# A change to a kernel

A Trainium2 kernel in raw Bass. Each change is traced through the code before it is run; then its result is given, and at the end why.

## The inputs

From the reference program:

~~~python
kernel_name = 'mk_early_fusion_d2_tok_img256_r4_790c99'
~~~

The reference program's inputs, by name, type and shape:

~~~text
x: float32 [64, 64, 64, 4]
txt: float32 [64, 32, 64]
L0_tok_W: float32 [128, 4]
L0_tok_b: float32 [128]
L0_attn_Win: float32 [64, 64]
L0_attn_bin_: float32 [64]
L0_attn_Wout: float32 [64, 64]
L0_attn_bout: float32 [64]
L0_attn_A: float32 [4, 64, 64]
L0_attn_Bm: float32 [4, 64, 64]
L0_attn_Cm: float32 [4, 64, 64]
L0_attn_Dm: float32 [4, 64, 64]
L0_ffn_gate_w: float32 [64, 16]
L0_ffn_gate_b: float32 [16]
L0_ffn_w1: float32 [16, 64, 128]
L0_ffn_b1: float32 [16, 128]
L0_ffn_w2: float32 [16, 128, 64]
L0_ffn_b2: float32 [16, 64]
L0_ffn_gamma: float32 [64]
L0_ffn_beta: float32 [64]
L1_attn_Wq: float32 [64, 512]
L1_attn_bq: float32 [512]
L1_attn_Wk: float32 [64, 512]
L1_attn_bk: float32 [512]
L1_attn_Wv: float32 [64, 512]
L1_attn_bv: float32 [512]
L1_attn_Wu: float32 [512, 64]
L1_attn_bu: float32 [64]
L1_ffn_U_i: float32 [64, 64]
L1_ffn_V_i: float32 [64, 64]
L1_ffn_b_i: float32 [64]
L1_ffn_U_f: float32 [64, 64]
L1_ffn_V_f: float32 [64, 64]
L1_ffn_b_f: float32 [64]
L1_ffn_U_c: float32 [64, 64]
L1_ffn_V_c: float32 [64, 64]
L1_ffn_b_c: float32 [64]
L1_ffn_U_o: float32 [64, 64]
L1_ffn_V_o: float32 [64, 64]
L1_ffn_b_o: float32 [64]
~~~

## The kernel

This version passes the check below. Parts that the changes do not touch are left out, as marked.

~~~python
from contextlib import ExitStack
import concourse.bass as bass
from concourse import mybir
F32 = mybir.dt.float32
F32R = mybir.dt.float32r
BF16 = mybir.dt.bfloat16
ALU = mybir.AluOpType
ACT = mybir.ActivationFunctionType
AX_X = mybir.AxisListType.X
def early_fusion(nc, x, txt, tok_W, tok_b, Win, bin_, Wout, bout, A, Bm, Cm, Dm,
                 gate_w, gate_b, w1, b1, w2, b2, gamma, beta,
                 Wq, bq, Wk, bk, Wv, bv, Wu, bu,
                 U_i, V_i, b_i, U_c, V_c, b_c, U_o, V_o, b_o, out):
    NB, TX, D, NF = x.shape
    TT = txt.shape[1]
    T = TX + TT
    NM = T // 2
    NK = NM // 2
# ... lines 19 to 21 left out
    E, _, F = w1.shape
    NH = Wq.shape[1] // D
    NP = NH // 2
    EPS = 1e-5
    NEG = -1e30
    CH = 8
    NC = NM // CH
    KC = 4
    NJ = NK // KC
    QM = 4
    NQ = NM // QM
    RB = 32
    NR = T // RB
    GA = 16
# ... lines 36 to 38 left out
    with ExitStack() as ctx:
        def sb(name, shape, dt=F32):
            return ctx.enter_context(nc.sbuf_tensor(name, shape, dt))
# ... lines 42 to 45 left out
        UT = sb("UT", [128, NK, 2, D])
        UF = sb("UF", [128, NK, 128])
        Y1 = sb("Y1", [128, NM * D])
        Y2 = sb("Y2", [128, NM * D])
        XC = sb("XC", [128, NM * D])
        BIG = sb("BIG", [128, 32 * D * NF])
# ... lines 52 to 54 left out
        ident = sb("ident", [128, 128])
# ... lines 56 to 75 left out
        st = sb("st", [128, 4, NM])
# ... lines 77 to 81 left out
        w2s = sb("w2s", [F, E, D])
        b2f = sb("b2f", [3 * E, 2, D])
        b2p = sb("b2p", [3 * E, 3, 2 * D], BF16)
        gs = sb("gs", [128, 8, NM])
        sel = sb("sel", [64 + 3 * E, E, F], BF16)
        rev = sb("rev", [128, E])
# ... lines 88 to 93 stand in the diff
        b3 = sb("b3", [128, 3, NP])
        MMs = sb("MMs", [128, 2, 2, D])
        Wus = sb("Wus", [128, NP, D])
        NPt = sb("NPt", [128, NP, D])
        bus = sb("bus", [128, 1])
        am = sb("am", [128, 3, 4, 2 * GA])
# ... lines 100 to 102 left out
        def S(name):
            if name not in sems:
                sems[name] = sem(name)
            return sems[name]
        PS = ctx.enter_context(nc.psum_tensor("PS", [128, 8, 512], F32))
# ... lines 108 to 110 left out
        GP = UF[:, :, :].rearrange("p k c -> p (k c)").bitcast(BF16)
        PSb = PS[:, :, :].bitcast(BF16)
        MO = BIG[:, 0:2 * 512]
# ... lines 114 to 116 left out
        CW = 1024
        Xcen, Xsqr, Xnrm = [t[:, 0:512].rearrange("p (m d) -> p m d", d=D) for t in (XC, Y2, Y1)]
        AO = XD
        XA = BIG[:, 2048:2048 + TOK]
        XAb = XA.rearrange("p (b t) -> p b t", t=T)
        XAc = XA.rearrange("p (b c k a s) -> p c k a s b", c=NC, k=4, a=2, s=2)
# ... lines 123 to 129 stand in the diff
        G3 = 3 * HN
        Tb = LS[:, 0:2 * G3].rearrange("p (a c) -> p a c", a=2)
        TC = LS[:, 2 * G3:2 * G3 + HN]
        Cb = LS[:, 7 * HN:9 * HN].rearrange("p (a c) -> p a c", a=2)
        HC = LS[:, 9 * HN:10 * HN]
        HB = LS[:, 10 * HN:14 * HN].rearrange("p (a c) -> p a c", a=4)
        Ysum = Y1[:, 0:512].rearrange("p (m d) -> p m d", d=D)
        Ygam = Y1[:, 512:1024].rearrange("p (m d) -> p m d", d=D)
        Ynrm = Y1[:, 1024:1536].rearrange("p (m d) -> p m d", d=D)
        Ycen = XC[:, 2048:3072].rearrange("p (r m d) -> p r m d", r=2, d=D)
        Ysqr = Y2[:, 2048:3072].rearrange("p (r m d) -> p r m d", r=2, d=D)
        Xr = BIG[:, :].rearrange("p (m c) -> p m c", c=D * NF)
# ... lines 142 to 145 left out
        def ssm_scale(pool, l, j):
            n = l * NJ + j
            sj = slice(j * KC * 2, (j + 1) * KC * 2)
            pool.wait_ge(S("s_v"), n + 1)
            pool.tensor_tensor(st[:, 3, sj], st[:, 2, sj], mhalf[:, 0:KC * 2], ALU.pow).then_inc(S("s_r"), 1)
            pool.wait_ge(S("s_r"), n + 1)
            pool.tensor_tensor(ssm_cols(UT, j).rearrange("p (a d) -> p a d", d=D),
                               XC[:, j * 512:j * 512 + 512].rearrange("p (a d) -> p a d", d=D),
                               st[:, 3, sj].unsqueeze(2).to_broadcast([128, KC * 2, D]), ALU.mult).then_inc(S("s_un"), 1)
        def ssm_cols(t, j):
            return t[:, j * KC:(j + 1) * KC, :, :].rearrange("p k h d -> p (k h d)")
        def ln_dve(dve, p, src, ready, order=range(NC), between=None):
            def front(i, c):
# ... lines 159 to 161 left out
                dve.tensor_reduce(st[:, 0, sc], src[:, sc, :], AX_X, ALU.add).then_inc(S("ln_s"), 1)
                dve.wait_ge(S("ln_s"), n)
                dve.scalar_tensor_tensor(XC[:, c * 512:c * 512 + 512].rearrange("p (a d) -> p a d", d=D),
                                         st[:, 0, sc].unsqueeze(2).to_broadcast([128, CH, D]), -1.0 / D, src[:, sc, :],
                                         ALU.mult, ALU.add).then_inc(S("ln_c"), 1)
            def back(i, c):
# ... lines 168 to 170 left out
                dve.tensor_reduce(st[:, 2, sc], Y2[:, c * 512:c * 512 + 512].rearrange("p (a d) -> p a d", d=D),
                                  AX_X, ALU.add).then_inc(S("ln_v0"), 1)
                dve.wait_ge(S("ln_v0"), n)
                dve.tensor_scalar(st[:, 2, sc], st[:, 2, sc], 1.0 / D, EPS, ALU.mult, ALU.add).then_inc(S("ln_v"), 1)
# ... lines 175 to 187 left out
        def ln_pool(pool, p, dst, order=range(NC)):
# ... lines 189 to 192 left out
                pool.tensor_tensor(st[:, 3, sc], st[:, 2, sc], mhalf[:, 0:CH], ALU.pow).then_inc(S("ln_r"), 1)
# ... lines 194 to 196 left out
        def ln_no(j, r):
            return 2 * NC + 2 * j + r + 1
        def ln_last(c):
            return 4 * NC + c + 1
        def ln_part(r):
            return slice(r * CH, (r + 1) * CH)
# ... lines 203 to 215 left out
        def xs_pe(pe, lnp, after):
            for c in range(NC):
                pe.wait_ge(S("ln_o"), lnp * NC + c + 1)
                if c >= 2:
                    pe.wait_ge(S("xs_l"), 2 * (c - 1))
# ... lines 221 to 227 left out
        def xs_act(act, after):
            for c in range(NC):
                act.wait_ge(S("xs_tp"), c + 1)
                for a in range(2):
                    act.activation(XDp()[0:64, 4 * c:4 * c + 4, a, :], bank4(4 + c % 2)[64 * a:64 * a + 64], ACT.Copy).then_inc(S("xs_h"), 1)
                after(c)
        def xs_dve(dve, after):
            for c in range(NC):
                for a in range(2):
                    dve.wait_ge(S("xs_h"), 2 * c + a + 1)
                    dve.tensor_copy(XDp()[64:128, 4 * c:4 * c + 4, a, :], bank4(4 + c % 2)[64 * a:64 * a + 64]).then_inc(S("xs_l"), 1)
# ... lines 239 to 245 left out
        UNITS = []
        for r in range(NR):
            for g in range(NB // GA):
                for v in range(1 << r):
                    n = GA >> r
                    UNITS.append((r, r * (NB // GA) + g, GA * g + n * v, n, RB * (r + 1), v == 0, v == (1 << r) - 1))
        JOBS = [0]
# ... lines 253 to 258 stand in the diff
            return 128 if un[0] < 2 else un[4]
        def scores(un):
# ... lines 261 to 267 stand in the diff
            return stat_a(u, k).unsqueeze(3).to_broadcast([128, 2, UNITS[u][3], UNITS[u][4]])
        def next_u(u, us):
            r, G, v = UNITS[u][0], UNITS[u][1], u - first_unit(UNITS[u][1])
            if G + 1 >= NG or first_unit(G + 1) not in us:
                return ()
            return ((0, 1), (v,), ((), (0,), (1,), ())[v] if r == 2 else ())[r]
        block = ctx.enter_context(nc.Block())
        @block.sync
        def _(sp):
# ... lines 277 to 287 left out
            for s in range(2):
                r = slice(64 * s, 64 * s + 64)
# ... lines 290 to 292 left out
            sp.dma_start(binr[:, :], bin_.rearrange("(a n) -> a n", a=1).to_broadcast([128, D])).then_inc(S("ld_bd"), 16)
            sp.dma_start(boutr[:, :], bout.rearrange("(a n) -> a n", a=1).to_broadcast([128, D])).then_inc(S("ld_bd"), 16)
# ... lines 295 to 312 left out
            for t, v, n in ((gbr, gate_b, E), (gam, gamma, D), (bet, beta, D)):
                sp.dma_start(t[:, :], v.rearrange("(a n) -> a n", a=1).to_broadcast([128, n])).then_inc(S("ld_moe"), 16)
            ov = out.rearrange("b (m s) d -> s b m d", s=2)
            with sp.Fori(0, T // 4) as i:
                sp.wait_ge(S("l_out"), 2 * i + 2)
                for h in range(2):
                    sp.dma_start(ov[h, :, bass.ds(2 * i, 2), :], X[64 * h:64 * h + 64, bass.ds(2 * i, 2), :]).then_inc(S("st"), 16)
            sp.wait_ge(S("st"), 16 * 2 * (T // 4))
        @block.gpsimd
        def _(pool):
            done = {}
            def seq(ins, name):
                done[name] = done.get(name, 0) + 1
                ins.then_inc(S(name), 1)
                pool.wait_ge(S(name), done[name])
            seq(pool.memset(bds[:, :, :], 0.0), "bds0")
            seq(pool.memset(ident[:, :], 0.0), "id0")
            seq(pool.affine_select(out=ident[:, :], in_=ident[:, :], compare_op=ALU.not_equal, fill=1.0,
                               base=0, pattern=[[-1, 128]], channel_multiplier=1), "ident")
            seq(pool.memset(o128[:, :], 1.0 / HD), "cst")
            seq(pool.memset(cD[:, :], 1.0 / D), "cst")
            seq(pool.memset(mhalf[:, :], -0.5), "cst")
            seq(pool.memset(WB[:, :, :], 0.0), "cst")
            seq(pool.memset(lnab[:, :, 0], 1.0 / D), "cst")
            seq(pool.memset(lnab[:, :, 1], EPS), "cst")
            seq(pool.memset(lnab[:, L - 1, 0:1], (1.0 + EPS) / D), "cst")
            seq(pool.memset(lnab[:, L - 1, 1:2], EPS * EPS), "cst")
            seq(pool.tensor_copy(identb[:, :], ident[:, :]), "identb")
            seq(pool.memset(sel[:, :, :], 0.0), "sel")
            for g in range(3):
                for r in range(2):
                    seq(pool.affine_select(out=sel[:, :, :], in_=sel[:, :, :], compare_op=ALU.not_equal, fill=1.0,
                                       base=-E * g - 64 * r, pattern=[[-1, E], [0, F]], channel_multiplier=1), "sel")
            seq(pool.memset(mask[:, :], 0.0), "mask")
            seq(pool.memset(valid[:, :], 1.0), "mask")
            for h in range(NP):
                r = slice(RB * h, RB * h + RB)
                seq(pool.affine_select(out=mask[r, :], in_=mask[r, :], compare_op=ALU.is_gt, fill=NEG, base=0,
# ... lines 351 to 356 stand in the diff
            ln_pool(pool, 0, lambda c: halves(X)[:, c % (NC // 2) * CH:(c % (NC // 2) + 1) * CH, c // (NC // 2), :], order=FOLD)
            pool.wait_ge(S("ld_at"), 16 * 8)
            pool.wait_ge(S("ld_ls"), 16 * 12)
            for t, f in ((b3[:, :, :], 1.0 / D), (U3[:, 0:3:2, :], 0.5), (V3[:, 0:3:2, :], 0.25), (V3[:, 1, :], 0.5)):
                seq(pool.tensor_scalar(t, t, f, None, ALU.mult), "wsc")
            pool.wait_ge(S("ld_moe"), 16 * 8)
            seq(pool.memset(b2p[:, :, D:2 * D], 0.0), "b2z")
            for i in range(3):
                seq(pool.tensor_copy(b2p[:, i, 0:D], b2f[:, i % 2, :]), "b2c")
                if i < 2:
                    seq(pool.tensor_tensor(b2f[:, (i + 1) % 2, :], b2f[:, i % 2, :], b2p[:, i, 0:D], ALU.subtract), "b2c")
            pool.wait_ge(S("ln_c"), NC)
            pool.wait_ge(S("ld_bd"), 16 * 8)
            pool.tensor_tensor(H[:, :, :], H[:, :, :], boutr[:, :].unsqueeze(1).to_broadcast([128, NM, D]), ALU.add).then_inc(S("hb"), 1)
            with pool.Fori(0, L) as l:
                for j in range(NJ):
                    ssm_scale(pool, l, j)
            ln_pool(pool, 1, lambda c: X[:, c * CH:(c + 1) * CH, :])
            pool.wait_ge(S("ln_c"), 2 * NC)
            pool.tensor_tensor(H[:, :, :], H[:, :, :], bet[:, :].unsqueeze(1).to_broadcast([128, NM, D]), ALU.add).then_inc(S("hb"), 1)
# ... lines 377 to 398 stand in the diff
            pool.wait_ge(S("ones"), 1)
            def norm(c):
                pool.wait_ge(S("ln_v"), ln_last(c))
                pool.tensor_tensor(st[:, 3, 0:CH], st[:, 2, 0:CH], mhalf[:, 0:CH], ALU.pow).then_inc(S("ln_r"), 1)
                pool.wait_ge(S("ln_r"), ln_last(c))
                pool.tensor_tensor(Xnrm, Xcen, st[:, 3, 0:CH].unsqueeze(2).to_broadcast([128, CH, D]), ALU.mult).then_inc(S("ln_o"), 1)
            norm(0)
            pool.wait_ge(S("ln_o"), ln_last(0))
            pool.wait_ge(S("ao_tp"), NQ)
# ... lines 408 to 412 left out
        def _(act):
# ... lines 414 to 417 left out
            def power(i):
                act.wait_ge(S("p_kry"), i + 1)
                nxt = (Am if i == 0 else (Am2 if i % 2 else Am))
                act.activation(nxt[:, 1, :, :], PS[0:D, 1, 0:L * D].rearrange("p (l m) -> p l m", l=L), ACT.Copy).then_inc(S("p_at"), 1)
            power(0)
# ... lines 423 to 429 left out
            for j in range(NJ):
                act.wait_ge(S("w_tp"), j + 1)
                act.activation(UF[:, j * KC:(j + 1) * KC, :], bank4(4 + j % 2), ACT.Copy).then_inc(S("w_x"), 1)
            for j in range(NJ):
                act.wait_ge(S("s_tp"), j + 1)
                act.activation(UF[:, j * KC:(j + 1) * KC, :], bank4(4 + j % 2), ACT.Copy).then_inc(S("s_uf"), 1)
# ... lines 436 to 458 left out
            for h in range(2):
# ... lines 460 to 462 left out
                act.activation(NPt[r, :, :], PS[r, 6 + h, 2 * D:(2 + NP) * D].rearrange("p (c d) -> p c d", d=D), ACT.Copy).then_inc(S("NPt"), 1)
# ... lines 464 to 468 left out
            def square(j, r):
                act.wait_ge(S("ln_c"), ln_no(j, r))
                act.activation(Ysqr[:, r, :, :], Ycen[:, r, :, :], ACT.Square).then_inc(S("ln_q"), 1)
            def turned(j, a):
                if a == 0:
                    act.wait_ge(S("xs_tp"), NC + j + 1)
                r = slice(64 * a, 64 * a + 64)
                act.activation(XAc[0:64, j, :, a, :, :], PS[r, 7, :].rearrange("p (k s b) -> p k s b", k=4, s=2),
                               ACT.Identity, bias=1.0).then_inc(S("xs_h"), 1)
            def experts(i, first=False):
                for qq in range(2):
                    for e in range(E):
# ... lines 481 to 485 left out
                        if e == 1 and not (first and qq == 0):
                            act.wait_ge(S("m_d"), i * 2 * E + qq * E + 4)
                            act.activation(MO[:, (1 - qq) * 512:(2 - qq) * 512], PS[:, 6, :], ACT.Copy).then_inc(S("m_mo"), 1)
# ... lines 489 to 492 left out
                        if not first and e % 2:
                            if P in (7, 12):
                                square(i - 1, (P - 7) // 5)
                            if P == 14:
                                turned(i - 1, 0)
                                turned(i - 1, 1)
            experts(0, first=True)
            for i in range(1, NC):
# ... lines 501 to 510 stand in the diff
                    act.wait_ge(S("a_s"), first_unit(G - 1))
                act.activation(Ub[G % 2][:, :, 2 * half, :], PS[:, 6, :].rearrange("p (b i) -> p b i", i=RB), ACT.Copy).then_inc(S("u_ev0"), 1)
            def z_out(u):
                r, G, b0, n, w = UNITS[u][0:5]
                o = b0 % GA
                for k in range(n // 4):
# ... lines 517 to 520 left out
                    if G >= 2:
                        act.wait_ge(S("a_o"), G - 1)
                    act.activation(Zs[G % 2][:, o + k:o + n:n // 4, :], PS[:, 4, :].rearrange("p (x c) -> p x c", x=4),
                                   ACT.Copy).then_inc(S("z_ev0"), 1)
            def attend(us):
                for half in range(2):
                    u_out(UNITS[us[0]][1], half)
                for x in range(us[0], us[-1] + DRAIN + 2):
                    if x in us:
                        act.wait_ge(S("a_sub"), x + 1)
                        act.activation(probs(x), probs(x), ACT.Exp).then_inc(S("a_e"), 1)
                    if x - 4 in us and UNITS[x - 4][6]:
                        r, G, b0 = UNITS[x - 4][0:3]
                        b0 = b0 // GA * GA
                        act.wait_ge(S("a_o"), G + 1)
                        act.activation(AO[:, :].rearrange("p (t b) -> p b t", b=NB)[:, b0:b0 + GA, RB * r:RB * r + RB],
                                       PS[:, 6, :].rearrange("p (b i) -> p b i", i=RB), ACT.Identity, bias=bus[:, 0:1]).then_inc(S("o_ev"), 1)
                    if x in us and 0 in next_u(x, us):
                        u_out(UNITS[x][1] + 1, 0)
                    if x - 2 in us:
                        u, W = x - 2, rows(UNITS[x - 2])
                        act.wait_ge(S("a_t"), u + 1)
                        if u >= 2:
                            act.wait_ge(S("a_z"), JOBS[u - 1])
                        act.activation(PT[0:W, u % 2, :, :, :], PS[0:W, 2:4, :].rearrange("p a (x c) -> p a x c", x=4), ACT.Copy).then_inc(S("pt_ev"), 1)
                    if x - 3 in us:
# ... lines 547 to 552 stand in the diff
                act.activation(Xsqr, Xcen, ACT.Square).then_inc(S("ln_q"), 1)
            def copy_x(c, k):
                act.wait_ge(S("x_tp"), 2 * c + k + 1)
                act.activation(XF[0:D, bass.ds(c * CW + k * 512, 512)], PS[0:D, k, :], ACT.Copy).then_inc(S("x_f"), 1)
            def gates(c, u):
                t = 2 * CH * c + u
# ... lines 559 to 584 left out
        def _(dve):
            dve.wait_ge(S("ident"), 1)
            for h in range(2):
                dve.tensor_copy(ii[64 * h:64 * h + 64, :], ident[64 * h:64 * h + 64, 64 * h:64 * h + 64]).then_inc(S("ii"), 1)
# ... lines 589 to 745 left out
            def settle(j, k):
                def step(*ks):
                    return k in ks
                if step(0, 1, 2, 3):
                    q, odd = k // 2, k % 2
                    ps = PS[:, 7, :].rearrange("p (m a d) -> p m a d", a=2, d=D)[:, :, odd, :]
                    y = Ysum[:, q * QM:(q + 1) * QM, :]
                    if odd:
                        dve.wait_ge(S("mo_y"), 4 * j + k)
                        dve.tensor_tensor(y, ps, y, ALU.add).then_inc(S("mo_y"), 1)
                    else:
                        dve.wait_ge(S("mo_tp"), 2 * j + q + 1)
                        dve.tensor_tensor(y, ps, X[:, bass.ds(j * CH + q * QM, QM), :], ALU.add).then_inc(S("mo_y"), 1)
                if step(8):
                    dve.wait_ge(S("f_g"), j + 1)
                    h = H[:, bass.ds(j * CH, CH), :]
                    dve.tensor_tensor(h, h, Ygam, ALU.add).then_inc(S("f_h"), 1)
                    dve.wait_ge(S("f_h"), j + 1)
                r = 0 if k < 8 else 1
                src = H[:, bass.ds(j * CH, CH), :] if r else Ysum
                if step(4, 9):
                    if not r:
                        dve.wait_ge(S("mo_y"), 4 * j + 4)
                    dve.tensor_reduce(st[:, 0, ln_part(r)], src, AX_X, ALU.add).then_inc(S("ln_s"), 1)
                if step(5, 10):
                    dve.wait_ge(S("ln_s"), ln_no(j, r))
                    dve.scalar_tensor_tensor(Ycen[:, r, :, :], st[:, 0, ln_part(r)].unsqueeze(2).to_broadcast([128, CH, D]), -1.0 / D,
                                             src, ALU.mult, ALU.add).then_inc(S("ln_c"), 1)
                if step(6, 11):
                    dve.wait_ge(S("ln_q"), ln_no(j, r))
                    dve.tensor_reduce(st[:, 2, ln_part(r)], Ysqr[:, r, :, :], AX_X, ALU.add).then_inc(S("ln_v0"), 1)
                if step(7, 12):
                    dve.wait_ge(S("ln_v0"), ln_no(j, r))
                    dve.tensor_scalar(st[:, 2, ln_part(r)], st[:, 2, ln_part(r)], 1.0 / D, EPS, ALU.mult, ALU.add).then_inc(S("ln_v"), 1)
                if step(13, 14):
                    a = k - 13
                    r = slice(64 * a, 64 * a + 64)
                    dve.wait_ge(S("xs_h"), 2 * (NC + j) + a + 1)
                    dve.tensor_scalar(XAc[64:128, j, :, a, :, :], PS[r, 7, :].rearrange("p (k s b) -> p k s b", k=4, s=2),
                                      1.0, None, ALU.add).then_inc(S("xs_l"), 1)
            SETTLE = {2: (0, 1), 4: (2, 3), 5: (4,), 6: (5,), 7: (6, 7), 9: (8,), 10: (9,), 11: (10,), 12: (11, 12), 15: (13, 14)}
            def experts(i, first=False):
                for qq in range(2):
                    for e in range(E):
# ... lines 790 to 793 left out
                        dve.tensor_tensor(Hb[:, e % 4, :], PS[:, 4 + e % 2, :], Rb[:, e % 4, :], ALU.mult).then_inc(S("m_h"), 1)
# ... lines 795 to 798 left out
                            gate(1, step - 1)
                        if not first and e % 2:
                            for k in SETTLE.get(step // 2, ()):
                                settle(i - 1, k)
            experts(0, first=True)
# ... lines 804 to 820 stand in the diff
                    dve.wait_ge(S("a_s"), first_unit(G - 1))
                dve.tensor_copy(Ub[G % 2][:, :, 2 * half + 1, :], PS[:, 7, :].rearrange("p (b i) -> p b i", i=RB)).then_inc(S("u_ev1"), 1)
            def z_out(u):
                r, G, b0, n, w = UNITS[u][0:5]
                o = b0 % GA
                for k in range(n // 4):
# ... lines 827 to 830 left out
                    if G >= 2:
                        dve.wait_ge(S("a_o"), G - 1)
                    dve.tensor_copy(Zs[G % 2][:, o + k:o + n:n // 4, :], PS[:, 5, :].rearrange("p (x c) -> p x c", x=4)).then_inc(S("z_ev1"), 1)
            def attend(us):
                for half in range(2):
                    u_out(UNITS[us[0]][1], half)
                for x in range(us[0], us[-1] + DRAIN + 2):
                    if x - 1 in us:
                        u = x - 1
                        dve.wait_ge(S("a_e"), u + 1)
                        dve.tensor_reduce(stat_a(u, 1), probs(u), AX_X, ALU.add).then_inc(S("a_sm"), 1)
                        dve.wait_ge(S("a_sm"), u + 1)
                        if UNITS[u][0] == 0:
                            dve.reciprocal(stat_a(u, 2), stat_a(u, 1)).then_inc(S("a_rc"), 1)
                            dve.wait_ge(S("a_rc"), u + 1)
# ... lines 846 to 851 stand in the diff
                        dve.wait_ge(S("a_mx"), x + 1)
# ... lines 853 to 859 stand in the diff
                        dve.wait_ge(S("a_xt"), u + 1)
                        if u >= 2:
                            dve.wait_ge(S("a_z"), JOBS[u - 1])
                        dve.tensor_copy(XT[0:W, u % 2, :, :], PS[0:W, 7, 0:4 * D].rearrange("p (x d) -> p x d", d=D)).then_inc(S("xt_ev"), 1)
                    if x - 3 in us:
# ... lines 865 to 871 stand in the diff
                    for q in (2 * c, 2 * c + 1):
                        ps = PS[:, 4 + q % 4, :].rearrange("p (m a d) -> p m a d", a=2, d=D)
                        hc = H[:, q * QM:(q + 1) * QM, :]
                        if a == 0:
                            dve.wait_ge(S("ao_tp"), q + 1)
                        else:
                            dve.wait_ge(S("a_h"), 4 * c + q % 2 + 1)
                        dve.tensor_tensor(hc, ps[:, :, a, :], hc, ALU.add).then_inc(S("a_h"), 1)
            def norm(c, k):
                h = H[:, bass.ds(c * CH, CH), :]
                if k == 0:
                    dve.tensor_reduce(st[:, 0, 0:CH], h, AX_X, ALU.add).then_inc(S("ln_s"), 1)
                if k == 1:
                    dve.wait_ge(S("ln_s"), ln_last(c))
                    dve.scalar_tensor_tensor(Xcen, st[:, 0, 0:CH].unsqueeze(2).to_broadcast([128, CH, D]), -1.0 / D, h,
                                             ALU.mult, ALU.add).then_inc(S("ln_c"), 1)
                if k == 2:
                    dve.wait_ge(S("ln_q"), ln_last(c))
                    dve.tensor_reduce(st[:, 2, 0:CH], Xsqr, AX_X, ALU.add).then_inc(S("ln_v0"), 1)
                if k == 3:
                    dve.wait_ge(S("ln_v0"), ln_last(c))
                    dve.tensor_scalar(st[:, 2, 0:CH], st[:, 2, 0:CH], 1.0 / D, EPS, ALU.mult, ALU.add).then_inc(S("ln_v"), 1)
            def cell(i, u, first=False):
# ... lines 895 to 899 left out
                dve.scalar_tensor_tensor(Cb[:, 0, :], tb[:, 0:HN], 1.0, tb[:, HN:2 * HN], ALU.add, ALU.mult).then_inc(S("l_a"), 1)
                dve.wait_ge(S("l_a"), t + 1)
                if first and u == 0:
                    dve.tensor_scalar(Cb[:, 1, :], Cb[:, 0, :], 0.5, None, ALU.mult).then_inc(S("l_c"), 1)
                else:
                    dve.wait_ge(S("l_hc"), t)
                    dve.scalar_tensor_tensor(Cb[:, 1, :], Cb[:, 0, :], 0.5, HC, ALU.mult, ALU.add).then_inc(S("l_c"), 1)
                dve.wait_ge(S("l_tc"), t + 1)
                dve.scalar_tensor_tensor(HB[:, u, :], tb[:, 2 * HN:G3], 1.0, TC, ALU.add, ALU.mult).then_inc(S("l_h"), 1)
                dve.wait_ge(S("l_h"), t + 1)
                dve.scalar_tensor_tensor(HC, HB[:, u, :], 0.5, Cb[:, 1, :], ALU.mult, ALU.mult).then_inc(S("l_hc"), 1)
                if u % 2 == 0 and not (first and u == 0):
                    output(2 * i + u // 2 - 1, (u // 2 - 1) % 2)
            def output(m, par):
                dve.wait_ge(S("l_tp"), m + 1)
                dve.scalar_tensor_tensor(X[:, bass.ds(m, 1), :].rearrange("p a d -> p (a d)"), PS[:, 4 + par, 0:D], 0.5,
                                         H[:, bass.ds(m, 1), :].rearrange("p a d -> p (a d)"), ALU.mult, ALU.add).then_inc(S("l_out"), 1)
# ... lines 917 to 937 left out
        def _(pe):
# ... lines 939 to 976 left out
            def normalised(j):
# ... lines 978 to 980 left out
                for k in range(KC):
                    mm = pe.transpose(PS[:, 4 + j % 2, k * 128:k * 128 + 128], xk[:, j * KC + k, :, :].rearrange("p h d -> p (h d)"), ident[:, :])
                mm.then_inc(S("w_tp"), 1)
            def win(j):
# ... lines 985 to 987 left out
                for k in range(KC):
                    mm = pe.matmul(PS[:, j % 3, k * 128:k * 128 + 128], UF[:, j * KC + k, :], bdt[:, 0, :], start=True, stop=True)
                mm.then_inc(S("w_mm"), 1)
            def toeplitz(l, j):
                pe.wait_ge(S("s_uf"), l * NJ + j + 1)
                for tt in range(2 * KC * j, 2 * KC * (j + 1)):
                    o = T // 2 - 1 - tt
                    r = slice(64 * (tt % 2), 64 * (tt % 2) + 64)
                    mm = pe.matmul(PS[r, 6, 0:T], UF[:, tt // 2, r],
# ... lines 997 to 999 left out
            def du(l, j):
                if j >= 3:
                    pe.wait_ge(S("s_gelu"), l * NJ + j - 2)
                for k in range(KC):
                    mm = pe.matmul(PS[:, j % 3, k * 128:k * 128 + 128], UF[:, j * KC + k, :],
                                   bdt[:, l + 1, :], start=(k == 0), stop=False)
            def spread(j):
                c = Cx[:, :].rearrange("p (h k s) -> p s k h", h=2, s=2)
                for s in range(2):
                    r = slice(64 * s, 64 * s + 64)
                    mm = pe.matmul(PS[r, j % 3, :].rearrange("p (k h d) -> p k h d", h=2, d=D), ii[:, :].bitcast(F32),
                                   c[:, s, j * KC:(j + 1) * KC, :].unsqueeze(3).to_broadcast([128, KC, 2, D]), start=False, stop=True)
                mm.then_inc(S("s_du"), 1)
            def feature_major(j):
                for k in range(KC):
                    mm = pe.transpose(PS[:, 4 + j % 2, k * 128:k * 128 + 128], UT[:, j * KC + k, :, :].rearrange("p h d -> p (h d)"), ident[:, :])
# ... lines 1016 to 1127 left out
            def sums_out(j, q):
                pe.wait_ge(S("m_mo"), 2 * j + q + 3)
                if q:
                    pe.wait_ge(S("mo_y"), 4 * j + 2)
                else:
                    pe.wait_ge(S("xs_l"), 2 * (NC + j))
                for k in range(QM):
                    last = pe.transpose(PS[:, 7, k * 128:(k + 1) * 128], MO[:, q * 512 + k * 128:q * 512 + (k + 1) * 128], ident[:, :])
                last.then_inc(S("mo_tp"), 1)
            def norm_out(j):
                pe.wait_ge(S("ln_o"), ln_no(j, 1))
                pe.wait_ge(S("mo_y"), 4 * j + 4)
                for k in range(4):
                    last = pe.transpose(PS[:, 7, k * 128:k * 128 + 128], Ynrm[:, 2 * k:2 * k + 2, :].rearrange("p m d -> p (m d)"), ident[:, :])
                last.then_inc(S("xs_tp"), 1)
            def down(n):
                q, p = n // E, n % E
                if p == 0:
                    pe.wait_ge(S("m_mo"), q + 2)
# ... lines 1147 to 1151 left out
            def up(n):
                q, p = n // E, n % E
                pe.wait_ge(S("m_r"), n + 2)
                for e in (p, p + 1):
                    r = slice(64 * (e % 2), 64 * (e % 2) + 64)
                    pe.matmul(PS[:, e % 4, :], W1f[r, e, :], XD[r, q * 512:(q + 1) * 512], start=True, stop=True).then_inc(S("m_z"), 1)
            def weigh(n):
                q, p = n // E, n % E
                pe.wait_ge(S("m_h"), n + 4)
                for e in (p, p + 1):
                    r = slice(64 * (e % 2), 64 * (e % 2) + 3 * E)
                    pe.matmul(PS[:, 4 + e % 2, :], sel[r, e, :], GP[r, q * 512:(q + 1) * 512], start=True, stop=True).then_inc(S("m_g"), 1)
            for n in range(0, NQ * E, 2):
# ... lines 1165 to 1174 left out
                    if P == 12:
                        pe.wait_ge(S("gchain"), gates_done(1, GOPS))
                    gates_turn(P - 10)
                if i and P in (2, 4):
                    sums_out(i - 1, P // 4)
                if i and P == 14:
# ... lines 1181 to 1195 stand in the diff
                              start=True, stop=True).then_inc(S("a_u"), 1)
            def score(u):
                r, G, b0, n, w = UNITS[u][0:5]
                pe.wait_ge(S("u_ev0"), 2 * G + 2)
# ... lines 1200 to 1205 stand in the diff
                        pe.matmul(PS[:, a, b * w:(b + 1) * w], Ub[G % 2][p, b0 % GA + b, :, :].rearrange("p h i -> p (h i)"),
                                  XAb[p, b0 + b, 0:w], start=(b == 0), stop=False)
                for a in range(2):
# ... lines 1209 to 1214 stand in the diff
                if u:
# ... lines 1216 to 1222 stand in the diff
                pe.wait_ge(S("u_ev1"), nU)
                pe.wait_ge(S("xt_ev"), u)
                m = n // 4
                for x in range(4):
                    for k in range(m):
                        mm = pe.matmul(PS[w * k:w * k + w, 7, x * D:(x + 1) * D], XAb[0:64, b0 + m * x + k, 0:w], ident[0:64, 0:64],
                                       start=True, stop=True)
                mm.then_inc(S("a_xt"), 1)
            def gather(u):
                r, _, b0, n, w = UNITS[u][0:5]
                pe.wait_ge(S("pt_ev"), u + 1)
                pe.wait_ge(S("xt_ev"), u + 1)
                m = n // 4
                for k0 in range(0, m, 2):
# ... lines 1237 to 1240 left out
                    for x in range(4):
                        for k in ks:
                            p = slice(w * k, w * k + w)
                            for a in range(2):
                                mm = pe.matmul(PS[64 * a:64 * a + 64, 4 + (JOBS[u] + k) % 2, x * 128:(x + 1) * 128], XT[p, u % 2, x, :],
                                               PT[p, u % 2, a, x, :], start=True, stop=True)
                            if x == 3:
                                mm.then_inc(S("a_z"), 1)
            def project(G, u, nU):
                pe.wait_ge(S("u_ev0"), nU)
                pe.wait_ge(S("z_ev0"), (JOBS[u + 1] + 1) // 2)
                pe.wait_ge(S("z_ev1"), JOBS[u + 1] // 2)
                pe.wait_ge(S("o_ev"), G)
                for c in range(NP):
                    mm = pe.matmul(PS[64 * (c % 2):64 * (c % 2) + 64, 6, :], NPt[:, c, :], Zs[G % 2][:, :, RB * c:RB * c + RB],
                                   start=(c < 2), stop=(c >= 2))
                mm.then_inc(S("a_o"), 1)
            def attend(us):
                nU, nO, nX = 2 * UNITS[us[0]][1], UNITS[us[0]][1], us[0]
                for half in range(2):
                    queries(UNITS[us[0]][1], half, nU, nO, nX)
                    nU += 1
                for x in range(us[0], us[-1] + DRAIN + 2):
                    if x in us:
                        score(x)
                    if x - 4 in us and UNITS[x - 4][6]:
                        project(UNITS[x - 4][1], x - 4, nU)
                        nO += 1
# ... lines 1269 to 1274 stand in the diff
                        nX += 1
                    if x - 3 in us:
                        gather(x - 3)
# ... lines 1278 to 1287 stand in the diff
            for q in range(NQ):
                pe.wait_ge(S("o_ev"), NG)
                if q >= 4:
                    pe.wait_ge(S("a_h"), 4 * (q // 2 - 2) + 3 + q % 2)
                for k in range(QM):
                    m = q * QM + k
                    mm = pe.transpose(PS[:, 4 + q % 4, k * 128:(k + 1) * 128], AO[:, m * 128:(m + 1) * 128], ident[:, :])
                mm.then_inc(S("ao_tp"), 1)
            def turn_x(c, k):
                if k == 0:
                    pe.wait_ge(S("ln_o"), ln_last(c))
                    pe.nop().then_inc(S("x_go"), 1)
                for p in (2 * k, 2 * k + 1):
                    mm = pe.transpose(PS[0:D, p // 4, (p % 4) * 128:(p % 4 + 1) * 128], Xnrm[:, p, :], ident[:, :])
                if k % 2:
                    mm.then_inc(S("x_tp"), 1)
            def gates_x(k, g):
# ... lines 1305 to 1309 left out
                if g < 2:
                    dst = PS[:, 2 + k % 2, 0:8 * HN].rearrange("p (s g b) -> p s g b", g=2, b=HN)[:, :, g, :]
                else:
                    dst = PS[:, 6 + k % 2, 0:4 * HN].rearrange("p (s b) -> p s b", b=HN)
                for h in range(2):
                    mm = pe.matmul(dst[64 * h:64 * h + 64], U3[:, g, :], xt[:, :, h, :], start=(g != 1), stop=(k == 0), skip_group_check=True)
                return mm
            def gates_h(t):
                s, par = t % 4, t // 4 % 2
                pe.wait_ge(S("l_h"), t)
                for g in range(3):
                    b, o = (2 + par, (2 * s + g) * HN) if g < 2 else (6 + par, s * HN)
                    for h in range(2):
                        r = slice(64 * h, 64 * h + 64)
                        mm = pe.matmul(PS[r, b, o:o + HN], V3[r, g, :], HB[r, (t - 1) % 4, :], start=False, stop=True, skip_group_check=True)
                    if g:
                        mm.then_inc(S(("l_vg", "l_vo")[g - 1]), 1)
            def out_tp(m):
# ... lines 1328 to 1330 left out
                for a in range(2):
                    for h in range(2):
                        r = slice(64 * h, 64 * h + 64)
                        o = slice(64 * a + HN * h, 64 * a + HN * h + HN)
                        mm = pe.matmul(PS[o, 4 + m % 2, 0:D], HB[r, 2 * (m % 2) + a, :], ident[r, r], start=True, stop=True)
                mm.then_inc(S("l_tp"), 1)
# ... lines 1337 to 1377 left out
~~~

## The check

Each version is built for the chip and then run in the instruction-level simulator with its race detector on. The run must end, and the outputs must be finite and agree with the reference within bounds. A version can fail by a data race, a semaphore race, a deadlock, NaN or inf, wrong values, a read of memory that it has not written, or a refusal by the build. The simulator fills memory that was never written with NaN and refuses most reads of bytes that still belong to an earlier tile.

## Change 1, to the kernel above

~~~diff
--- before.py
+++ after.py
@@ -88,6 +88,7 @@
         gam = sb("gam", [128, D])
         bet = sb("bet", [128, D])
         mask = sb("mask", [128, RB], BF16)
+        maskT = sb("maskT", [128, NP, RB])
         valid = sb("valid", [128, 1])
         W3T = sb("W3T", [128, 3, NP, D])
         s3 = sb("s3", [128, 3 * NP])
@@ -123,7 +124,8 @@
         UTf = UT[:, :, :, :].rearrange("p k h d -> p (k h d)")
         Ub = [t.rearrange("p (b h i) -> p b h i", h=NP, i=RB) for t in (UTf[:, 0:2048], EX[:, 0:2048])]
         Zs = [t.rearrange("p (b c) -> p b c", b=GA) for t in (XC[:, 0:2048], EX[:, 2048:4096])]
-        Pb = Y1[:, :].rearrange("p (n a c) -> p n a c", n=3, a=2)
+        UFf = UF[:, :, :].rearrange("p k c -> p (k c)")
+        Pb = [t.rearrange("p (a c) -> p a c", a=2) for t in (Y1[:, 1536:2560], UFf[:, 0:1024], BIG[:, 1024:2048])]
         PT = Y2[:, 0:2048].rearrange("p (n a x c) -> p n a x c", n=2, a=2, x=4)
         XT = UTf[:, 2048:2560].rearrange("p (n x d) -> p n x d", n=2, x=4)
         HN = NB // 2
@@ -253,6 +255,7 @@
         for un in UNITS:
             JOBS.append(JOBS[-1] + un[3] // 4)
         DRAIN = 4
+        TAIL = {0: (0, 1), 1: (2, 3, 4, 5), 2: (6, 7), 3: (8, 9, 10), 4: (11, 12), 5: (13, 14)}
         def first_unit(G):
             return [un[1] for un in UNITS].index(G)
         def rows(un):
@@ -261,7 +264,7 @@
             return PS[:, 0:2, 0:un[3] * un[4]].rearrange("p a (b w) -> p a b w", w=un[4])
         def probs(u):
             un = UNITS[u]
-            return Pb[:, u % 3, :, 0:un[3] * un[4]].rearrange("p a (b w) -> p a b w", w=un[4])
+            return Pb[u % 3][:, :, 0:un[3] * un[4]].rearrange("p a (b w) -> p a b w", w=un[4])
         def stat_a(u, k):
             return am[:, u % 3, k, 0:2 * UNITS[u][3]].rearrange("p (a b) -> p a b", a=2)
         def spread_a(u, k):
@@ -351,6 +354,11 @@
                                    pattern=[[-1, RB]], channel_multiplier=1), "mask")
                 seq(pool.affine_select(out=valid[r, :], in_=valid[r, :], compare_op=ALU.is_gt, fill=0.0, base=0,
                                    pattern=[[0, 1]], channel_multiplier=1), "mask")
+            seq(pool.memset(maskT[:, :, :], 0.0), "mask")
+            for h in range(128 // RB):
+                r = slice(RB * h, RB * h + RB)
+                seq(pool.affine_select(out=maskT[r, :, :], in_=maskT[r, :, :], compare_op=ALU.is_gt, fill=NEG, base=0,
+                                   pattern=[[0, NP], [1, RB]], channel_multiplier=-1), "mask")
             seq(pool.memset(bus[D:128, :], 0.0), "bus0")
             for e in range(E):
                 seq(pool.memset(rev[:, e:e + 1], float(E - e)), "rev")
@@ -377,22 +385,24 @@
             def power(j, r):
                 pool.wait_ge(S("ln_v"), ln_no(j, r))
                 pool.tensor_tensor(st[:, 3, ln_part(r)], st[:, 2, ln_part(r)], mhalf[:, 0:CH], ALU.pow).then_inc(S("ln_r"), 1)
+            def settle(j, r):
+                dst = (Ygam, Ynrm)[r]
+                power(j, r)
+                pool.wait_ge(S("ln_r"), ln_no(j, r))
+                pool.tensor_tensor(dst, Ycen[:, r, :, :], st[:, 3, ln_part(r)].unsqueeze(2).to_broadcast([128, CH, D]),
+                                   ALU.mult).then_inc(S("ln_o"), 1)
+                if r == 0:
+                    pool.wait_ge(S("ln_o"), ln_no(j, r))
+                    pool.tensor_tensor(dst, dst, gam[:, :].unsqueeze(1).to_broadcast([128, CH, D]), ALU.mult).then_inc(S("f_g"), 1)
             with pool.Fori(0, NC - 1) as j:
-                for r, dst in ((0, Ygam), (1, Ynrm)):
-                    power(j, r)
-                    pool.wait_ge(S("ln_r"), ln_no(j, r))
-                    pool.tensor_tensor(dst, Ycen[:, r, :, :], st[:, 3, ln_part(r)].unsqueeze(2).to_broadcast([128, CH, D]),
-                                       ALU.mult).then_inc(S("ln_o"), 1)
-                    if r == 0:
-                        pool.wait_ge(S("ln_o"), ln_no(j, r))
-                        pool.tensor_tensor(dst, dst, gam[:, :].unsqueeze(1).to_broadcast([128, CH, D]), ALU.mult).then_inc(S("f_g"), 1)
-            for r in range(2):
-                power(NC - 1, r)
-            pool.wait_ge(S("ln_o"), 4 * NC)
+                settle(j, 0)
+                settle(j, 1)
             def attend(us):
                 for u in us:
                     pool.wait_ge(S("a_rv"), u + 1)
                     pool.tensor_tensor(probs(u), probs(u), spread_a(u, 3), ALU.mult).then_inc(S("a_pn"), 1)
+                    if u in (1, 3):
+                        settle(NC - 1, u // 2)
             attend(range(len(UNITS)))
             pool.wait_ge(S("ao_tp"), 2)
             pool.memset(XF[D:D + 1, 0:CW], 1.0).then_inc(S("ones"), 1)
@@ -501,10 +511,6 @@
                 experts(i)
             act.wait_ge(S("m_d"), NQ * E + 4)
             act.activation(MO[:, 512:1024], PS[:, 6, :], ACT.Copy).then_inc(S("m_mo"), 1)
-            for r in range(2):
-                square(NC - 1, r)
-            for a in range(2):
-                turned(NC - 1, a)
             def u_out(G, half):
                 act.wait_ge(S("a_u"), 4 * G + 2 * half + 1)
                 if G >= 2:
@@ -547,6 +553,11 @@
                         z_out(x - 3)
                     if x in us and 1 in next_u(x, us):
                         u_out(UNITS[x][1] + 1, 1)
+                    if x in (1, 3):
+                        square(NC - 1, x // 2)
+                    if x == 5:
+                        turned(NC - 1, 0)
+                        turned(NC - 1, 1)
             attend(range(len(UNITS)))
             def square_x(c):
                 act.wait_ge(S("ln_c"), ln_last(c))
@@ -804,17 +815,6 @@
             dve.wait_ge(S("hb"), 2)
             for i in range(1, NC):
                 experts(i)
-            for k in range(15):
-                settle(NC - 1, k)
-                if k in (7, 12):
-                    r = 0 if k == 7 else 1
-                    dst = (Ygam, Ynrm)[r]
-                    dve.wait_ge(S("ln_r"), ln_no(NC - 1, r))
-                    dve.tensor_tensor(dst, Ycen[:, r, :, :], st[:, 3, ln_part(r)].unsqueeze(2).to_broadcast([128, CH, D]),
-                                      ALU.mult).then_inc(S("ln_o"), 1)
-                    if r == 0:
-                        dve.wait_ge(S("ln_o"), ln_no(NC - 1, r))
-                        dve.tensor_tensor(dst, dst, gam[:, :].unsqueeze(1).to_broadcast([128, CH, D]), ALU.mult).then_inc(S("f_g"), 1)
             def u_out(G, half):
                 dve.wait_ge(S("a_u"), 4 * G + 2 * half + 2)
                 if G >= 2:
@@ -846,6 +846,14 @@
                             dve.tensor_scalar(stat_a(u, 3), stat_a(u, 2), valid[:, 0:1], None, ALU.mult).then_inc(S("a_rv"), 1)
                         else:
                             dve.reciprocal(stat_a(u, 3), stat_a(u, 1)).then_inc(S("a_rv"), 1)
+                    if x in us and UNITS[x][0] == 0:
+                        dve.wait_ge(S("a_st"), x + 1)
+                        if x >= 3:
+                            dve.wait_ge(S("a_t"), x - 2)
+                        dve.tensor_tensor(Pb[x % 3].rearrange("p a (q c) -> p (a q) c", q=4), PS[:, 0:2, :].rearrange("p a (q c) -> p (a q) c", q=4),
+                                          maskT[:, :, :].rearrange("p h i -> p (h i)").unsqueeze(1).to_broadcast([128, 8, 128]), ALU.add).then_inc(S("st_ev"), 1)
+                        if 0 in next_u(x, us):
+                            u_out(UNITS[x][1] + 1, 0)
                     if x in us:
                         dve.wait_ge(S("a_s"), x + 1)
                         dve.tensor_reduce(stat_a(x, 0), scores(UNITS[x]), AX_X, ALU.max).then_inc(S("a_mx"), 1)
@@ -853,7 +861,7 @@
                         if x >= 3:
                             dve.wait_ge(S("a_t"), x - 2)
                         dve.tensor_tensor(probs(x), scores(UNITS[x]), spread_a(x, 0), ALU.subtract).then_inc(S("a_sub"), 1)
-                        if 0 in next_u(x, us):
+                        if UNITS[x][0] and 0 in next_u(x, us):
                             u_out(UNITS[x][1] + 1, 0)
                     if x - 2 in us:
                         u, W = x - 2, rows(UNITS[x - 2])
@@ -865,7 +873,9 @@
                         z_out(x - 3)
                     if x in us and 1 in next_u(x, us):
                         u_out(UNITS[x][1] + 1, 1)
-            dve.wait_ge(S("mask"), 2 + 2 * NP)
+                    for k in TAIL.get(x, ()):
+                        settle(NC - 1, k)
+            dve.wait_ge(S("mask"), 3 + 2 * NP + 128 // RB)
             attend(range(len(UNITS)))
             def att_residual(c):
                 for a in range(2):
@@ -1181,15 +1191,14 @@
                     norm_out(i - 1)
             pe.wait_ge(S("m_h"), NQ * E + 4)
             down(NQ * E - 2)
-            for q in range(2):
-                sums_out(NC - 1, q)
-            norm_out(NC - 1)
             def queries(G, half, nU, nO, nX):
                 r, b0 = G // (NB // GA), G % (NB // GA) * GA
                 pe.wait_ge(S("u_ev0"), nU)
                 pe.wait_ge(S("u_ev1"), nU)
                 pe.wait_ge(S("o_ev"), nO)
                 pe.wait_ge(S("xt_ev"), nX)
+                pe.wait_ge(S("xs_h"), 2 * NC + 4 * r + 4)
+                pe.wait_ge(S("xs_l"), 2 * NC + 4 * r + 4)
                 for h in range(2):
                     p = slice(64 * h, 64 * h + 64)
                     pe.matmul(PS[:, 6 + h, :], MMs[p, half, :, :].rearrange("p a d -> p (a d)"), XAb[p, b0:b0 + GA, RB * r:RB * r + RB],
@@ -1200,6 +1209,15 @@
                 pe.wait_ge(S("u_ev1"), 2 * G + 2)
                 if u:
                     pe.wait_ge(S("a_sub"), u)
+                if r == 0:
+                    for x in range(4):
+                        for k in range(4):
+                            for a in range(2):
+                                p = slice(64 * a, 64 * a + 64)
+                                mm = pe.matmul(PS[RB * k:RB * k + RB, a, x * 128:(x + 1) * 128], XAb[p, b0 + 4 * x + k, 0:RB],
+                                               Ub[G % 2][p, 4 * x + k, :, :].rearrange("p h i -> p (h i)"), start=True, stop=True)
+                    mm.then_inc(S("a_st"), 1)
+                    return
                 for b in range(n):
                     for a in range(2):
                         p = slice(64 * a, 64 * a + 64)
@@ -1209,6 +1227,12 @@
                     mm = pe.matmul(scores(UNITS[u])[:, a, :, RB * r:RB * r + RB], identb[:, :],
                                    mask[:, :].unsqueeze(1).to_broadcast([128, n, RB]), start=False, stop=True)
                 mm.then_inc(S("a_s"), 1)
+            def turn_s(u):
+                pe.wait_ge(S("st_ev"), u + 1)
+                for a in range(2):
+                    for x in range(4):
+                        mm = pe.transpose(PS[:, a, x * 128:(x + 1) * 128], Pb[u % 3][:, a, x * 128:(x + 1) * 128], ident[:, :])
+                mm.then_inc(S("a_s"), 1)
             def turn_p(u):
                 W = rows(UNITS[u])
                 pe.wait_ge(S("a_pn"), u + 1)
@@ -1216,7 +1240,7 @@
                     pe.wait_ge(S("pt_ev"), u)
                 for a in range(2):
                     for x in range(4):
-                        mm = pe.transpose(PS[0:W, 2 + a, x * 128:(x + 1) * 128], Pb[:, u % 3, a, x * W:(x + 1) * W], ident[:, :])
+                        mm = pe.transpose(PS[0:W, 2 + a, x * 128:(x + 1) * 128], Pb[u % 3][:, a, x * W:(x + 1) * W], ident[:, :])
                 mm.then_inc(S("a_t"), 1)
             def turn_keys(u, nU):
                 r, _, b0, n, w = UNITS[u][0:5]
@@ -1269,6 +1293,8 @@
                     if x in us and 0 in next_u(x, us):
                         queries(UNITS[x][1] + 1, 0, nU, nO, nX)
                         nU += 1
+                    if x in us and UNITS[x][0] == 0:
+                        turn_s(x)
                     if x - 2 in us:
                         turn_p(x - 2)
                         turn_keys(x - 2, nU)
@@ -1278,10 +1304,17 @@
                     if x in us and 1 in next_u(x, us):
                         queries(UNITS[x][1] + 1, 1, nU, nO, nX)
                         nU += 1
-            pe.wait_ge(S("xs_h"), 4 * NC)
-            pe.wait_ge(S("xs_l"), 4 * NC)
+                    if x in (0, 1, 5):
+                        pe.wait_ge(S("u_ev1"), nU)
+                        pe.wait_ge(S("xt_ev"), nX)
+                        if x < 2:
+                            sums_out(NC - 1, x)
+                            pe.wait_ge(S("mo_y"), 4 * NC - 2 + 2 * x)
+                        else:
+                            norm_out(NC - 1)
+                            pe.wait_ge(S("xs_l"), 4 * NC)
             pe.wait_ge(S("wsc"), 4)
-            pe.wait_ge(S("mask"), 2 + 2 * NP)
+            pe.wait_ge(S("mask"), 3 + 2 * NP + 128 // RB)
             pe.wait_ge(S("MMs"), 2)
             pe.wait_ge(S("NPt"), 2)
             attend(range(len(UNITS)))
~~~

### Trace

1. Hunks in order.
 - `maskT` is a new [128, NP, RB] fp32 SBUF tensor.
 - `Pb` moves from all of Y1 to Y1[1536:2560], UF[0:1024] and BIG[1024:2048].
 - `TAIL` is a new schedule, and `probs` indexes the new list.
 - Pool fills `maskT`, turns the body of its `Fori` loop into `settle(j, r)`, and calls it for the last chunk inside `attend` after u = 1 and 3.
 - ACT drops the last `square`/`turned` calls and places them at x = 1, 3, 5.
 - DVE drops its last settle loop, adds the `a_st`/`st_ev` mask add for r = 0, and runs `TAIL` in `attend`.
 - PE drops `sums_out(NC-1, 0..1)` and `norm_out(NC-1)` before `attend`. It adds `xs_h`/`xs_l` waits in `queries`, transposed scores for r = 0 in banks 0 and 1, and `turn_s`. The settle transposes into bank 7 move to the ends of iterations 0, 1 and 5, and the two `4 * NC` waits before `attend` go.

2. Sizes. The old `Pb` view (n=3, a=2) with 512-column units gives NM*D = 3072, so with D = 64, NM = 48, T = 96, NC = 6, NQ = 12 and NR = 3. The `out` view puts b on 64 partitions, so NB = 64, with 12 groups. NP = 4 follows from Zs (2048/16 = 128 = NP*RB). The units are u 0..3 (n=16, w=32), 4..11 (n=8, w=64) and 12..27 (n=4, w=96). `SETTLE` reaching step//2 = 15 fits E = 16. `maskT` costs 512 bytes per partition; the total cannot be formed from the printed lines.

3. Mask orientation. The old mask has partition i and free j, and keeps where i - j > 0. `maskT` has pattern `[[0, NP], [1, RB]]` and multiplier -1, so partition j and free i again keep i - j > 0. The memset counts 1 and the selects 4, so the `mask` total is 2 + 8 + 1 + 4 = 15, equal to `3 + 2 * NP + 128 // RB`. This closes.

4. Transposed score layout. Output partitions 32k + j with columns x*128 + (h i) hold batch 4x + k. `turn_s` turns each 128 block, giving column x*128 + 32k + j = 32*(4x+k) + j, the old layout. Are row tiles 0 and 64 sharing a bank? The a = 0 half goes to bank 0 and a = 1 to bank 1, so they do not. Every write is start and stop, and no sum is held open.

5. Handshake for r = 0. PE increments `a_st`; DVE waits x + 1, adds into Pb[x%3] and increments `st_ev`; `turn_s` waits u + 1 and increments `a_s`. DVE then waits `a_s` x + 1 before the max and the subtraction that overwrites Pb. At x = 3, slot 0 is reused after `a_t` ≥ 1, which `turn_p(0)` gives at x = 2. PE's `queries(G+1, 0)` stands before `turn_s`, and DVE's `u_out` stands between `st_ev` and the `a_s` wait, so neither waits on a later step of the other. Unit 4 and later take `a_s` from `score`, so the count stays u + 1.

6. New XA waits. Group row r needs chunks 2r and 2r + 1. The first phase gives 2*NC = 12, and each settled chunk adds 2, so r = 0 needs 16, r = 1 needs 20 and r = 2 needs 24. These match `2 * NC + 4 * r + 4`. Chunk 5 is turned at x = 5, and the r = 2 queries start at u = 10. The XA data are covered.

7. Bank 7 for the moved transposes. At x = 0, PE has nU = 4 and waits `u_ev1` ≥ 4, then `sums_out(5, 0)`, then `mo_y` ≥ 22. DVE does steps 0 and 1 in `TAIL[0]`, taking `mo_y` from 20 to 22. At x = 1, steps 2 and 3 take it to 24. At x = 5, `norm_out(5)` waits `ln_o` for r = 1, made by Pool after u = 3, and then `xs_l` ≥ 24. Inside the loop bank 7 is handed over.

8. The removed block also carried waits. Before the change, PE ran `down(NQ*E - 2)` and then `sums_out(5, 0)`, which waits `m_mo` ≥ 13 and `xs_l` ≥ 22. `sums_out(5, 1)` waits `m_mo` ≥ 14, and `norm_out(5)` and `xs_l` ≥ 24 followed, all before the first `queries`. What now stands between `down(190)` and the first `queries(0, 0, 0, 0, 0)`? Only `wsc` ≥ 4, `mask` ≥ 15, `MMs` ≥ 2 and `NPt` ≥ 2, then `u_ev0`, `u_ev1`, `o_ev` and `xt_ev` ≥ 0, and `xs_h`, `xs_l` ≥ 16.

9. Which bank is at stake? The first `queries` writes `PS[:, 6 + h, :]`, that is bank 6 for h = 0 and bank 7 for h = 1. ACT's last expert act is `act.wait_ge(S("m_d"), NQ * E + 4)` and then `act.activation(MO[:, 512:1024], PS[:, 6, :], ACT.Copy)`, with `m_mo` the last increment. That copy can start only when the final `down` has completed. PE issues the bank 6 query matmul straight behind that same `down`. Is there another edge from the copy to PE? `m_mo` ≥ 14 is waited only in `sums_out(5, 1)`, now at the end of x = 1. The body of `down` is partly left out, but it cannot wait on a copy that needs its own completion before producing `m_d`. The printed path from `down` to `queries` has no `m_mo` wait.

10. Could one of the four setup waits stand in? `wsc` and `mask` are Pool setup. `NPt` is incremented by ACT before its `experts` code. The increments of `MMs` are left out; the matrices it guards are constants, not made from the last expert sum, and nothing printed ties it to the final copy. `xs_h` ≥ 16 and `xs_l` ≥ 16 were reached when chunk 1 was turned; chunk 4 takes them to 22, and even that precedes no `m_mo`. So the ACT read and the PE write of bank 6 are unordered. The Trainium skill's PSUM page says a TensorE write with a ScalarE access of one bank and quadrant at once is a collision, to be guarded per bank by semaphore.

11. Bank 7 has the same hole. DVE increments `m_h` for step 31 of the last `experts` and only afterwards runs `settle(4, 13)` and `settle(4, 14)`, which read `PS[r, 7, :]`. PE's `m_h` ≥ NQ*E + 4 is met before those reads, and `xs_l` ≥ 16 does not cover 21 and 22. The h = 1 query matmul can overwrite chunk 4's transpose while DVE reads it.

12. Slots of `Pb`. UF[0:1024] is GP columns 0..2047, quads 0 to 3, whose last PE reads precede `a_st` in PE order. Y1[1536:2560] lies past Ynrm's end at 1536. BIG[1024:2048] lies between MO and XA; aliases of it in the omitted lines are not visible.

13. Weighing. Masks, layout and the new handshake hold, and no cycle was found. The bank 6 write by the first `queries` against ACT's last MO copy has no ordering on any schedule, and the copy's natural time is exactly when PE goes on. The bank 7 overlap is a second one of the same kind. Damaged values would follow, but the race detector meets the unordered pair first. The forecast is a data race.

Verdict before the run: it fails with a data race (chance of passing: 6 in 100).

### Result

The version failed with a data race.

~~~text
PsumBankConflict: PSUM bank conflict (core 0): PE WRITE(PS) and the earlier DVE READ(PS) both use PSUM bank 7, partitions 0-31, and nothing orders them: the earlier instruction is DVE instruction #551 and engine PE is only synchronized with DVE instructions through #550.
Prior Instruction I-3236 : DVE TensorScalarPtr wait:S[xs_h]>=21 out=[dt.float32@BIG_set+526400:[[8192, 64], [4, 4], [1, 2], [96, 64]]] in=[dt.float32@PS_set+3584:[[4096, 64], [1, 512]], 1] op0=AluOpType.add reverse0=False op1=AluOpType.bypass reverse1=False apply_transpose=False is_tensor_scalar_addr=False is_scalar_tensor_tensor=False is_tensor_tensor_scan=False negate_second_output=False  update:S[xs_l]++1
Current Instruction I-6447 :  PE Matmult out=[dt.float32@PS_set+3584:[[4096, 128], [1, 512]]] in=[dt.float32@BIG_set+526336:[[8192, 64], [96, 16], [1, 32]], dt.float32@MMs_set+16384:[[256, 64], [1, 128]]] start_tensor_calc=True stop_tensor_calc=True tile_size=(64, 128) tile_position=(64, 0)  update:S[a_u]++1
~~~

## Trying a fix

Step 11 found it: DVE #551, waiting xs_h ≥ 21, is settle(4, 13), and the PE matmul at tile_position (64, 0) is the first h = 1 query. Bank 7 needs xs_l ≥ 22 before attend; step 9's bank 6 hole needs m_mo ≥ 14.

~~~diff
--- before.py
+++ after.py
@@ -1192,4 +1192,6 @@
             pe.wait_ge(S("m_h"), NQ * E + 4)
             down(NQ * E - 2)
+            pe.wait_ge(S("m_mo"), NQ + 2)
+            pe.wait_ge(S("xs_l"), 4 * NC - 2)
             def queries(G, half, nU, nO, nX):
                 r, b0 = G // (NB // GA), G % (NB // GA) * GA
~~~

The count 22 is reached by settle(4, 14), which itself waits for ACT's two reads of bank 7; the count 14 is the final MO copy. Neither increment needs anything PE issues after the last down, so no cycle arises. The moved steps at x = 0, 1 and 5 close on paper. What remains is a hidden alias of the new Pb slots in lines left out, so a pass is likely. Chance of passing: 84 in 100.

The patched version passed the check.

The run confirms that the two waits remove the reported race, and that no other fault shows in the simulator; the patched version was not run on a chip. It cures the fault and keeps the moved settle work inside `attend`. Given up is some overlap: the first h = 0 query also waits for the bank 7 readers. The `m_mo` wait was not tested alone, so the bank 6 hole rests on the code. The printed lines show only 12 of the 14 `m_mo` increments; that the final copy is the fourteenth is read from `sums_out(5, 1)`, which waits for 14 before it reads the columns of `MO` that this copy writes.

## Why change 1 failed

The deciding rule, from the Trainium skill's PSUM page, is that two engines on one bank and quadrant need an ordering; that page measures an error and wrong read data when they overlap, so a chip's result can be wrong. Before the change, the `sums_out` and `norm_out` calls and the two `4 * NC` waits supplied it ahead of the first `queries`.

The trace in hindsight. The forecast was right. Step 11 decided it: it names the pair that the run reported.
Step 13 puts the weight on the bank 6 write and calls bank 7 "a second one of the same kind". Both pairs can stand, but the one reported is bank 7.
Step 10 has one false clause, that chunk 4's counts of 22 precede "no `m_mo`": ACT runs `turned(4, 1)`, which takes `xs_h` to 22, before its last copy takes `m_mo` to 14. What holds is that neither count can show the copy is done, so the step's conclusion stands.
The bank 6 hole of steps 9 and 10 was not reported; it is likely real, and the patched version closes it with `m_mo` at 14. Step 10 rested partly on the left-out `MMs` increments, and step 9 on the left-out body of `down`. The patched version's pass clears, in the simulator, the aliases that step 12 left open and the handshakes of steps 5 and 7.

To carry over. When a block is moved later on an engine, list the semaphore waits it carried and check, for each PSUM bank and quadrant that the code now running in its place touches, that this code is still ordered after every earlier access there by another engine.
